# A change to a kernel

A Trainium2 kernel in raw Bass. Each change is traced through the code before it is run; then its result is given, and at the end why.

## The inputs

From the reference program:

~~~python
kernel_name = 'mk_xattn_ffn_d1_seqx_r4_a9b2b3'
~~~

The reference program's inputs, by name, type and shape:

~~~text
x: float32 [4, 512, 512]
itok_BxS_13_99985: int32 [4, 512]
ctx_2048: float32 [4, 512, 512]
L0_ffn_G: float32 [512, 8]
L0_ffn_gate_w: float32 [8, 64, 512]
L0_ffn_up_w: float32 [8, 64, 512]
L0_ffn_down_w: float32 [8, 512, 64]
L0_ffn_lora_A: float32 [8, 16, 512]
L0_ffn_lora_B: float32 [8, 512, 16]
~~~

## The kernel

This version passes the check below. Parts that the changes do not touch are left out, as marked.

~~~python
from contextlib import ExitStack
import concourse.bass as bass
from concourse import mybir
F32 = mybir.dt.float32
F32R = mybir.dt.float32r
F16 = mybir.dt.float16
I32 = mybir.dt.int32
U32 = mybir.dt.uint32
ALU = mybir.AluOpType
ACT = mybir.ActivationFunctionType
AX_X = mybir.AxisListType.X
P = 128
D = 512
KB = D // P
TOKENS = 4 * 512
TILES = TOKENS // P
E1, VOCAB = 4, 25000
STEPS = TILES + E1 - 1
E2, FE, LR = 8, 64, 16
UP = 2 * FE + LR
DK = FE + LR
EPS = 1e-5
CTX = KB * D
HALF = CTX // 2
NB = E2 - 1
CAP = TOKENS + P
DUMMY = NB * CAP
XROWS = DUMMY + P
META = 4
ROW = D + META
REC = D + 2 * META
RSTD, MEAN, GATE, DEST = range(META)
NOWHERE = 1 << 20
# ... lines 34 to 40 stand in the diff
    tokens = tiles * P - (E1 - 1) * (P - 1)
    return -(-(tokens - NB * (P - 1)) // P)
EARLY_BATCH = [2, 3]
# ... lines 44 to 50 stand in the diff
WARM = 40
def build(nc, x, token_ids, ctx_t, w_up, w_route, w_down, out):
    rows_a, rows_b = (nc.dram_tensor(n, [XROWS, ROW], F32, kind="Internal").ap() for n in ("rows_a", "rows_b"))
    sums_b = nc.dram_tensor("sums_b", [XROWS, D], F32, kind="Internal").ap()
    with ExitStack() as stack:
        def sb(name, shape, dt=F32):
            return stack.enter_context(nc.sbuf_tensor(name, shape, dt))
        def ps(name):
# ... lines 59 to 64 stand in the diff
            up_whole = whole[:, up0:down0].rearrange("p (k v f) -> p k v f", v=2, f=UP)
            down_whole = whole[:, down0:down0 + E2 * D].rearrange("p (e d) -> p e d", d=D)
        ctx_lo = sb("ctx_lo", [P, E1 * KB, D], F32R)
        up_w = sb("up_w", [P, KB * E2, 2, UP], F32R)
        down_lo = sb("down_lo", [P, E2, D], F32R)
        down_hi = sb("down_hi", [P, E2, D], F32R)
# ... lines 71 to 77 stand in the diff
        rec = sb("rec", [P, RRING, REC])
        xn = sb("xn", [P, 2, D])
        xT_hi, xT_lo = (sb(n, [P, 2, D], F32R) for n in ("xT_hi", "xT_lo"))
        x2T = sb("x2T", [P, D])
# ... lines 82 to 88 stand in the diff
        var_eps, rstd = sb("var_eps", [P, 2]), sb("rstd", [P, 2])
# ... lines 90 to 96 left out
        before = sb("before", [P, len(BATCHES), 2 * E2], F16)
# ... lines 98 to 103 left out
        col = sb("col", [P, P], I32)
        part = sb("part", [P, 1], I32)
        ident = sb("ident", [P, P])
        below, ones = sb("below", [P, P], F16), sb("ones", [P, P], F16)
        one_f = sb("one_f", [P, E2])
# ... lines 109 to 122 left out
        is_e, carry, upto, upto_own, tile_used, first_e = (
            scrap(1500 + 64 * i, E1 * TILES).rearrange("p (e c) -> p e c", c=TILES) for i in range(6))
        ids, token = (scrap(2060 + TILES * i, TILES).bitcast(I32) for i in range(2))
# ... lines 126 to 142 stand in the diff
        def rank_bank(b):
            return p_rt if b == len(BATCHES) - 1 else p_y1 if b == len(BATCHES) - 2 else p_a
        p_x, p_u, p_o = (p_xT, p_a), (p_h, p_x2T), (p_y, p_y1)
        ids_landed, route_landed = sem("ids_landed"), sem("route_landed")
        up_landed = sem("up_landed")
        down_landed = sem("down_landed")
        ctx_landed = [sem(f"ctx_landed{e}") for e in range(E1)]
# ... lines 150 to 152 left out
        slots_ready, rows_ready, fill_ready = sem("slots_ready"), sem("rows_ready"), sem("fill_ready")
# ... lines 154 to 161 left out
        ahi_ready, alo_ready, y_ready = sem("ahi_ready"), sem("alo_ready"), sem("y_ready")
        x1_ready, bn6_2_ready, mean2_ready, stats2_ready = (
            sem(n) for n in ("x1_ready", "bn6_2_ready", "mean2_ready", "stats2_ready"))
        rstd2_ready, xc_ready, x2T_ready, x2T_out = (
            sem(n) for n in ("rstd2_ready", "xc_ready", "x2T_ready", "x2T_out"))
        logits_ready, logits_out = sem("logits_ready"), sem("logits_out")
        route_step, onehot_ready, rank_ready = sem("route_step"), sem("onehot_ready"), sem("rank_ready")
        before_ready, region_ready = sem("before_ready"), sem("region_ready")
        z_ready, z_silu_ready = sem("z_ready"), sem("z_silu_ready")
        stats_put, dest_ready = sem("stats_put"), sem("dest_ready")
# ... lines 172 to 184 stand in the diff
        block = stack.enter_context(nc.Block())
# ... lines 186 to 196 left out
        def rec_slot(t):
            return t % RRING if t < LAST0 else t - LAST0
# ... lines 199 to 202 left out
        def pair_slot(s):
            n = s % ARING
            return pair_x_early[:, n, :] if n < EARLY else pair_x_late[:, n - EARLY, :]
        def pair_x_of(s):
            start = META if s < PHASE else 0
            return pair_slot(s)[:, start:start + D]
        def pair_meta(s, which):
            start = (0 if s < PHASE else D) + which
            return pair_slot(s)[:, start:start + 1]
        @block.sync
        def _(sp):
            sp.dma_start(ids, token_ids).then_inc(ids_landed, 16)
            for e in range(E1):
                if e == E1 - 1:
                    sp.wait_ge(x_landed[0], 16)
                sp.dma_start(ctx_whole[:, e * CTX:(e + 1) * CTX], ctx_t[:, e, :]).then_inc(ctx_landed[e], 16)
            sp.dma_start(route_w[:], w_route).then_inc(route_landed, 16)
            sp.wait_ge(x_landed[5], 16)
            for i in range(KB):
# ... lines 222 to 276 stand in the diff
            nc.gpsimd.memset(neg_one[:], -1.0).then_inc(half_ready, 1)
# ... lines 278 to 283 stand in the diff
                    pool.wait_ge(x1_ready, r - XRING + 1)
# ... lines 285 to 292 left out
            def inverse_deviation2(t):
                pool.wait_ge(stats2_ready, t + 1)
                nc.gpsimd.tensor_tensor(rstd2[:, t:t + 1], var_eps2[:, t:t + 1], neg_half[:],
# ... lines 296 to 301 stand in the diff
                nc.gpsimd.indirect_dma_start(
                    out=rows, out_offset=bass.IndirectOffsetOnAxis(ap=dest[:, t, phase:phase + 1], axis=0),
                    in_=rec[:, rec_slot(t), cols], in_offset=None, bounds_check=XROWS - 1, oob_is_err=False,
                ).then_inc(done[rec_slot(t)], 16)
            def split_ctx(e, half, ready):
                pool.wait_ge(ctx_hi_ready, e + 1)
                lo, whole, hi = ctx_half(e, half)
                nc.gpsimd.tensor_tensor(lo, whole, hi.bitcast(F32), ALU.subtract).then_inc(ready, 1)
            def split_lo(n):
                pool.wait_ge(w2_hi_ready, n + 1)
                whole, hi, lo = piece(n)
                nc.gpsimd.tensor_tensor(lo, whole, hi.bitcast(F32), ALU.subtract).then_inc(w2_lo_ready, 1)
# ... lines 314 to 321 stand in the diff
            nc.gpsimd.tensor_tensor(put[:, :, 0, :], put[:, :, 1, :],
                                    token_f.unsqueeze(2).broadcast_to([P, TILES, STEPS]),
                                    ALU.mult).then_inc(puts_ready, 1)
# ... lines 325 to 334 left out
            pool.wait_ge(ctx_lo_ready, 2 * E1 - 3)
# ... lines 336 to 353 stand in the diff
                    inverse_deviation(k + 3)
                if k >= 2:
# ... lines 356 to 366 stand in the diff
                store(s)
# ... lines 368 to 371 left out
            for i in range(ORING):
                pool.wait_ge(stored[i], 16 * ((PAIRS - i + ORING - 1) // ORING))
        @block.scalar
        def _(sc):
# ... lines 376 to 396 left out
            def copy_x2T(t):
                sc.wait_ge(x2T_ready, t + 1)
                nc.scalar.activation(x2T[:], p_x2T[:], ACT.Copy).then_inc(x2T_out, 1)
            def route_exp(b):
                n = BATCHES[b][1] - BATCHES[b][0]
                sc.wait_ge(z_ready, b + 1)
                nc.scalar.activation(z_silu[:, 0:n, :], z[:, 0:n, :], ACT.Silu, bias=neg_one[:]).then_inc(z_silu_ready, 1)
            def put_stats(b):
                t0, t1 = BATCHES[b]
                s0, s1 = rec_slot(t0), rec_slot(t1 - 1) + 1
                sc.wait_ge(rstd2_ready, t1)
                for at in (0, META + D):
                    nc.scalar.activation(rec[:, s0:s1, at + RSTD], rstd2[:, t0:t1], ACT.Copy)
                    last = nc.scalar.activation(rec[:, s0:s1, at + MEAN], mean_var2[:, t0:t1, 0], ACT.Copy)
                last = nc.scalar.activation(rec[:, s0:s1, REC - 1].bitcast(I32), sorted_f[:, 0, t0:t1], ACT.Copy)
                last.then_inc(stats_put, 1)
# ... lines 413 to 422 left out
            def copy_b(s):
# ... lines 424 to 426 left out
                nc.scalar.activation(up_b[:, s % 2, :], p_u[s % 2][:, UP:2 * UP], ACT.Copy,
                                     scale=pair_meta(s, RSTD)).then_inc(up_b_ready, 1)
            def gate_silu(s):
                sc.wait_ge(t2_ready, s + 1)
                if s >= 2:
                    sc.wait_ge(gated_ready, s - 1)
                nc.scalar.activation(gate2[:, s % 2, :], t2[:, s % 2, 0:FE], ACT.Silu).then_inc(gate2_ready, 1)
            def ah2(s):
# ... lines 435 to 445 stand in the diff
                if 0 <= i - 1 < PAIRS:
# ... lines 447 to 456 stand in the diff
            split_ctx_hi(E1 - 1)
            for k in range(STEPS):
# ... lines 459 to 467 left out
                for b, (t0, t1) in enumerate(BATCHES):
                    if k == t1 + 3:
                        route_exp(b)
# ... lines 471 to 476 stand in the diff
            copy_x2T(STEPS - 2)
            hi2(1)
# ... lines 479 to 500 stand in the diff
            done = {sort_step: 0, route_step: 0, list_step: 0}
            def step(ins, on=sort_step):
                done[on] += 1
                ins.then_inc(on, 1)
                dve.wait_ge(on, done[on])
# ... lines 506 to 547 left out
            for half in range(2):
                shape = [P, TILES // 2, P]
                some = slice(half * TILES // 2, (half + 1) * TILES // 2)
# ... lines 551 to 563 left out
            def split_ctx(e, half):
                dve.wait_ge(ctx_hi_ready, e + 1)
# ... lines 566 to 578 stand in the diff
                dve.wait_ge(x_landed[r % XRING], 16 * (r // XRING + 1))
                nc.vector.bn_stats(bn6[:, parity, :], xin[:, r % XRING, :]).then_inc(bn6_ready, 1)
# ... lines 581 to 598 left out
            def lo_act(r):
                dve.wait_ge(ahi_ready, r + 1)
                nc.vector.tensor_tensor(aT_lo[:], p_aT[:], aT_hi[:].bitcast(F32), ALU.subtract).then_inc(alo_ready, 1)
# ... lines 602 to 621 left out
            def choose(t):
                c = t % 2 * E2
                dve.wait_ge(logits_ready, t + 1)
                nc.vector.tensor_copy(logits[:, t, :], p_rt[:, c:c + E2]).then_inc(logits_out, 1)
                dve.wait_ge(logits_out, t + 1)
                step(nc.vector.max(top8[:, t, :], logits[:, t, :]), route_step)
                step(nc.vector.max_index(top8_at[:, t, :], top8[:, t, :], logits[:, t, :]), route_step)
            def owners(b):
# ... lines 630 to 649 left out
                dve.wait_ge(route_step, done[route_step])
# ... lines 651 to 657 stand in the diff
                dve.wait_ge(z_silu_ready, b + 1)
# ... lines 659 to 666 left out
                nc.vector.reciprocal(z_sum_inv[:, 0:n], z_sum[:, 0:n])
# ... lines 668 to 673 stand in the diff
                                             onehot[:, ts].rearrange("p t m e -> p t (m e)"), ALU.mult), route_step)
# ... lines 675 to 677 left out
                nc.vector.tensor_copy(rec[:, ss, DEST].bitcast(U32), dest[:, ts, 1]).then_inc(dest_ready, 1)
            def early_list(part):
                do = list_step
# ... lines 681 to 697 stand in the diff
                step(nc.vector.tensor_reduce(at_expert[:, 0, 0:n], past[:, 0, 0:n, :], AX_X, ALU.add), do)
                nc.vector.tensor_copy(pair_expert[:, steps], at_expert[:, 0, 0:n])
                step(nc.vector.tensor_tensor(past[:, 0, 0:n, :], past[:, 0, 0:n, :],
# ... lines 701 to 707 stand in the diff
                nc.vector.tensor_scalar(ends[:, 0, :], ends[:, 0, :], float(n), None, ALU.min)
                step(nc.vector.tensor_scalar(starts[:], starts[:], float(n), None, ALU.min), do)
                step(nc.vector.tensor_tensor(left[:, 0, :], ends[:, 0, :], starts[:], ALU.subtract), do)
# ... lines 711 to 748 stand in the diff
                                        ALU.subtract).then_inc(lo2_ready, 1)
            def combine(s):
                dve.wait_ge(up_b_ready, s + 1)
# ... lines 752 to 755 left out
            def gate_up(s):
                dve.wait_ge(gate2_ready, s + 1)
                nc.vector.tensor_tensor(t2[:, s % 2, FE:2 * FE], t2[:, s % 2, FE:2 * FE], gate2[:, s % 2, :],
                                        ALU.mult).then_inc(gated_ready, 1)
            def al2(s):
                dve.wait_ge(ah2_ready, s + 1)
                cols = slice(s % 2 * P, s % 2 * P + P)
# ... lines 763 to 780 stand in the diff
                if 0 <= i - 1 < PAIRS:
# ... lines 782 to 789 stand in the diff
            split_ctx(1, 0)
# ... lines 791 to 799 left out
            for k in range(STEPS):
# ... lines 801 to 812 left out
                if k >= 3:
# ... lines 814 to 852 stand in the diff
# ... lines 853 to 855 left out
            nc.tensor.matmul(p_rt[:, E1:2 * E1], ones[:], counts[:], start=True, stop=True).then_inc(offsets_ready, 1)
            pe.wait_ge(puts_ready, 1)
            for c in range(TILES):
                if c % (TILES // 2) == 0:
                    pe.wait_ge(onehots_ready, c // (TILES // 2) + 1)
                last = nc.tensor.matmul(p_rt[:, 0:2 * STEPS], in_lo[:, c, :], put[:, c].rearrange("p v s -> p (v s)"),
# ... lines 862 to 877 left out
            def turn_x2(t):
                pe.wait_ge(xc_ready, t + 1)
                if t >= 1:
                    pe.wait_ge(x2T_out, t)
                for i in range(KB):
                    last = nc.tensor.transpose(p_x2T[:, blk(i)], rec[:, rec_slot(t), META + i * P:META + (i + 1) * P], ident[:])
                last.then_inc(x2T_ready, 1)
            def route(t):
                c = t % 2 * E2
                pe.wait_ge(x2T_out, t + 1)
                if t == 0:
                    pe.wait_ge(route_landed, 16)
                    pe.wait_ge(rows_ready, 3)
                if t >= 1:
                    pe.wait_ge(logits_out, t)
                for i in range(KB):
                    last = nc.tensor.matmul(p_rt[:, c:c + E2], x2T[:, blk(i)], route_w[:, i * E2:(i + 1) * E2],
                                            start=(i == 0), stop=(i == KB - 1))
                last.then_inc(logits_ready, 1)
# ... lines 897 to 970 left out
            def tx(s):
                pe.wait_ge(pair_landed[s % ARING], 16 * (s // ARING + 1))
                if s < 2:
                    pe.wait_ge(xlo_ready, STEPS)
                else:
                    pe.wait_ge(lo2_ready, s - 1)
                rows = pair_x_of(s)
                for i in range(KB):
                    last = nc.tensor.transpose(p_x[s % 2][:, blk(i)], rows[:, blk(i)], ident[:])
                last.then_inc(tx_ready, 1)
# ... lines 981 to 1002 left out
            def ta(s):
                pe.wait_ge(gated_ready, s + 1)
                if s == 0:
                    pe.wait_ge(alo_ready, STEPS)
                else:
                    pe.wait_ge(al2_ready, s)
                nc.tensor.transpose(p_aT[0:DK, s % 2 * P:s % 2 * P + P], t2[:, s % 2, FE:UP], ident[:]).then_inc(ta_ready, 1)
            def down(s):
# ... lines 1011 to 1015 left out
                if s == 0:
                    pe.wait_ge(x1_ready, STEPS)
                elif s == 1:
                    pe.wait_ge(lists_ready, len(EARLY_BATCH))
                if s >= 2:
                    pe.wait_ge(pair_done, s - 1)
                to = p_o[s % 2][:]
                nc.tensor.matmul(to, aT_hi[0:DK, cols], w[0], start=True, stop=False)
                nc.tensor.matmul(to, aT_hi[0:DK, cols], w[1], start=False, stop=False)
                pe.wait_ge(al2_ready, s + 1)
                nc.tensor.matmul(to, aT_lo[0:DK, cols], w[0], start=False, stop=True).then_inc(o_ready, 1)
# ... lines 1027 to 1059 left out
            tx(0)
            l1_second(STEPS - 1)
            turn_x2(STEPS - 2)
            tx(1)
            route(STEPS - 2)
            pe.wait_ge(w2_lo_ready, PIECES)
            up(0)
            tx(2)
            turn_x2(STEPS - 1)
            up(1)
            ta(0)
            route(STEPS - 1)
            up(2)
            ta(1)
            tx(3)
            down(0)
            total(len(BATCHES) - 1)
            rank(len(BATCHES) - 1)
            tx(4)
            for i in range(3, PAIRS + 2):
                pair_iteration(i)
def kernel(x, itok_BxS_13_99985, ctx_2048, L0_ffn_G, L0_ffn_gate_w, L0_ffn_up_w, L0_ffn_down_w, L0_ffn_lora_A,
# ... lines 1082 to 1086 left out
    gate, up, lora_a = (np.asarray(a).transpose(2, 0, 1) for a in (L0_ffn_gate_w, L0_ffn_up_w, L0_ffn_lora_A))
# ... lines 1088 to 1104 left out
~~~

## The check

Each version is built for the chip and then run in the instruction-level simulator with its race detector on. The run must end, and the outputs must be finite and agree with the reference within bounds. A version can fail by a data race, a semaphore race, a deadlock, NaN or inf, wrong values, a read of memory that it has not written, or a refusal by the build. The simulator fills memory that was never written with NaN and refuses most reads of bytes that still belong to an earlier tile.

## Change 1, to the kernel above

~~~diff
--- before.py
+++ after.py
@@ -34,7 +34,8 @@
 PHASE = TILES + NB - 1
 PAIRS = 2 * PHASE
 XRING, RRING = 6, 8
-ARING, YRING, ORING = 14, 6, 6
+ARING, YRING, ORING = 14, 6, 10
+SUMS_BEHIND, FINISH_BEHIND = 8, 3
 BATCHES = [(0, 4), (4, 8), (8, 12), (12, 15), (15, 19)]
 LAST0 = BATCHES[-1][0]
 def surely_full(tiles):
@@ -44,7 +45,7 @@
 PARTS = [0] + [surely_full(BATCHES[b][1]) for b in EARLY_BATCH]
 EARLY = PARTS[-1]
 REST = PHASE - EARLY
-assert (YRING * D + (ARING - EARLY) * ROW + REC) <= E1 * CTX
+assert YRING * D + (ARING - EARLY) * ROW <= E1 * CTX and ORING * D <= E1 * CTX
 UP_PIECES = 2 * KB
 PIECES = UP_PIECES + E2
 PIECE0 = 3
@@ -59,6 +60,8 @@
             return stack.enter_context(nc.psum_tensor(name, [P, D], F32))
         def sem(name):
             return stack.enter_context(nc.semaphore(name))
+        with nc.sbuf_tensor("pair_out", [P, ORING, D], F32) as pair_out:
+            pass
         with nc.sbuf_tensor("whole", [P, E1 * CTX + KB * E2 * 2 * UP + E2 * D], F32) as whole:
             up0, down0 = E1 * CTX, E1 * CTX + KB * E2 * 2 * UP
             ctx_whole = whole[:, 0:up0]
@@ -71,7 +74,6 @@
         with ExitStack() as late:
             pair_sum = late.enter_context(nc.sbuf_tensor("pair_sum", [P, YRING, D], F32))
             pair_x_late = late.enter_context(nc.sbuf_tensor("pair_x_late", [P, ARING - EARLY, ROW], F32))
-            fill = late.enter_context(nc.sbuf_tensor("fill", [P, REC], F32))
         ctx_hi = sb("ctx_hi", [P, E1 * KB, D], F32R)
         route_w = sb("route_w", [P, KB * E2])
         xin = sb("xin", [P, XRING, D])
@@ -82,7 +84,7 @@
         act = sb("act", [P, D])
         aT_hi, aT_lo = (sb(n, [P, D], F32R) for n in ("aT_hi", "aT_lo"))
         pair_x_early = sb("pair_x_early", [P, EARLY, ROW])
-        pair_out, x1_pair = xin[:, 0:ORING, :], xn
+        fill_a, fill_b = pair_x_early[:, 0, :], pair_x_early[:, 1, :]
         up_b, t2 = sb("up_b", [P, 2, UP]), sb("t2", [P, 2, UP])
         gate2 = sb("gate2", [P, 2, FE])
         bn6, mean_var = sb("bn6", [P, 2, 6]), sb("mean_var", [P, 2, 2])
@@ -126,17 +128,20 @@
         token_f = scrap(2100, TILES)
         own, tile_start, first_own = (scrap(1900 + TILES * i, TILES) for i in range(3))
         slot, slot_lo, slot_hi = (scrap(1980 + TILES * i, TILES).bitcast(I32) for i in range(3))
-        full_from, some_from = sb("full_from", [1, TILES]), sb("some_from", [1, TILES])
-        region_row = sb("region_row", [1, 2, NB])
-        reached = sb("reached", [1, 2, NB, TILES])
-        n_tiles, left, ends, width = (sb(n, [1, 2, NB]) for n in ("n_tiles", "left", "ends", "width"))
-        starts, taken = sb("starts", [1, NB]), sb("taken", [1, 2, E2])
-        carry2 = sb("carry2", [1, 2, NB])
-        past = sb("past", [1, 2, PHASE, NB])
-        at_expert, at_row = sb("at_expert", [1, 2, PHASE]), sb("at_row", [1, 2, PHASE])
-        taken_row = sb("taken_row", [1, 1])
-        pair_expert, pair_row = sb("pair_expert", [1, PAIRS], I32), sb("pair_row", [1, PAIRS], I32)
-        fill_row = sb("fill_row", [1, 2, NB], I32)
+        full_from, some_from = sb("full_from", [P, TILES]), sb("some_from", [P, TILES])
+        region_row = sb("region_row", [P, 2, NB + 1])
+        reached = sb("reached", [P, 2, NB, TILES])
+        n_tiles, left, ends, width = (sb(n, [P, 2, NB]) for n in ("n_tiles", "left", "ends", "width"))
+        starts, taken = sb("starts", [P, NB]), sb("taken", [P, 2, E2])
+        carry2 = sb("carry2", [P, 2, NB])
+        past = sb("past", [P, 2, PHASE, NB])
+        at_expert, at_row = sb("at_expert", [P, 2, PHASE]), sb("at_row", [P, 2, PHASE])
+        taken_row = sb("taken_row", [P, 1])
+        pair_expert, pair_row = sb("pair_expert", [P, PAIRS], I32), sb("pair_row", [P, PAIRS], I32)
+        limit, limit_rise = sb("limit", [P, 2, NB + 1]), sb("limit_rise", [P, 2, NB])
+        at_limit, past_limit = sb("at_limit", [P, 2, PHASE]), sb("past_limit", [P, 2, PHASE, NB])
+        part_f, surplus = sb("part_f", [P, 1]), sb("surplus", [P, PAIRS - EARLY])
+        off_limit, dest_now = sb("off_limit", [P, PAIRS - EARLY], U32), sb("dest_now", [P, ORING], U32)
         p_xT, p_x2T, p_h, p_aT, p_y, p_rt, p_a, p_y1 = (
             ps(n) for n in ("p_xT", "p_x2T", "p_h", "p_aT", "p_y", "p_rt", "p_a", "p_y1"))
         TOTAL0 = 128
@@ -172,13 +177,14 @@
         scattered_a = [sem(f"scattered_a{i}") for i in range(RRING)]
         scattered_b = [sem(f"scattered_b{i}") for i in range(RRING)]
         total_ready, list_step, lists_ready = sem("total_ready"), sem("list_step"), sem("lists_ready")
-        filled_a, filled_b = sem("filled_a"), sem("filled_b")
+        surplus_ready, dest_taken = sem("surplus_ready"), sem("dest_taken")
+        filled = sem("filled")
         pair_landed = [sem(f"pair_landed{i}") for i in range(ARING)]
         sum_landed = [sem(f"sum_landed{i}") for i in range(YRING)]
         tx_ready, hi2_ready, lo2_ready = sem("tx_ready"), sem("hi2_ready"), sem("lo2_ready")
         u_ready, gate2_ready = sem("u_ready"), sem("gate2_ready")
-        t2_ready, gated_ready, up_b_ready, x1_back = (
-            sem(n) for n in ("t2_ready", "gated_ready", "up_b_ready", "x1_back"))
+        t2_ready, gated_ready, up_b_ready, evicted = (
+            sem(n) for n in ("t2_ready", "gated_ready", "up_b_ready", "evicted"))
         ta_ready, ah2_ready, al2_ready = sem("ta_ready"), sem("ah2_ready"), sem("al2_ready")
         o_ready, pair_done = sem("o_ready"), sem("pair_done")
         stored = [sem(f"stored{i}") for i in range(ORING)]
@@ -222,55 +228,49 @@
                 blocks = slice(i * E2, (i + 1) * E2)
                 sp.dma_start(up_whole[:, blocks, 1, :], w_up[:, blocks, :]).then_inc(up_landed, 16)
             sp.dma_start(down_whole[0:DK], w_down).then_inc(down_landed, 16)
+            sp.wait_ge(fill_ready, 1)
+            for row in (*range(0, DUMMY, CAP), DUMMY):
+                rows = slice(row, row + P)
+                sp.dma_start(rows_a[rows, :], fill_a).then_inc(filled, 16)
+                sp.dma_start(rows_b[rows, :], fill_b).then_inc(filled, 16)
+                sp.dma_start(sums_b[rows, :], fill_b[:, 0:D]).then_inc(filled, 16)
+            row_of = {}
             def load_pair(s):
                 if s >= ARING:
                     sp.wait_ge(stored[(s - ARING) % ORING], 16 * ((s - ARING) // ORING + 1))
-                row = sp.value_load(pair_row[0:1, s:s + 1], min_val=0, max_val=DUMMY)
+                row_of[s] = sp.value_load(pair_row[0:1, s:s + 1], min_val=0, max_val=DUMMY)
                 rows = rows_a if s < PHASE else rows_b
-                sp.dma_start(pair_slot(s), rows[bass.ds(row, P), :]).then_inc(pair_landed[s % ARING], 16)
+                sp.dma_start(pair_slot(s), rows[bass.ds(row_of[s], P), :]).then_inc(pair_landed[s % ARING], 16)
+                if s < PHASE:
+                    del row_of[s]
             def load_sum(s):
                 n = s - PHASE
                 if n >= YRING:
                     sp.wait_ge(pair_done, s - YRING + 1)
-                row = sp.value_load(pair_row[0:1, s:s + 1], min_val=0, max_val=DUMMY)
-                sp.dma_start(pair_sum[:, n % YRING, :], sums_b[bass.ds(row, P), :]).then_inc(sum_landed[n % YRING], 16)
-            def fill_region(phase, e):
-                row = sp.value_load(fill_row[0:1, phase, e:e + 1], min_val=0, max_val=DUMMY)
-                if phase == 0:
-                    sp.dma_start(rows_a[bass.ds(row, P), :], fill[:, 0:ROW]).then_inc(filled_a, 16)
-                else:
-                    sp.dma_start(rows_b[bass.ds(row, P), :], fill[:, META:REC]).then_inc(filled_b, 16)
-                    sp.dma_start(sums_b[bass.ds(row, P), :], fill[:, META:META + D]).then_inc(filled_b, 16)
+                sp.dma_start(pair_sum[:, n % YRING, :],
+                             sums_b[bass.ds(row_of.pop(s), P), :]).then_inc(sum_landed[n % YRING], 16)
+            sp.wait_ge(filled, 3 * 16 * (NB + 1))
             for part in range(len(EARLY_BATCH)):
                 sp.wait_ge(lists_ready, part + 1)
                 for i in range(RRING):
                     sp.wait_ge(scattered_a[i], 16 * rec_users(i, BATCHES[EARLY_BATCH[part]][1]))
                 for s in range(PARTS[part], PARTS[part + 1]):
                     load_pair(s)
-            sp.wait_ge(fill_ready, 1)
-            sp.dma_start(rows_a[DUMMY:XROWS, :], fill[:, 0:ROW]).then_inc(filled_a, 16)
-            sp.dma_start(rows_b[DUMMY:XROWS, :], fill[:, META:REC]).then_inc(filled_b, 16)
-            sp.dma_start(sums_b[DUMMY:XROWS, :], fill[:, META:META + D]).then_inc(filled_b, 16)
+            sp.wait_ge(y_ready, STEPS)
             sp.wait_ge(lists_ready, len(EARLY_BATCH) + 1)
-            for e in range(NB):
-                fill_region(0, e)
             for i in range(RRING):
                 sp.wait_ge(scattered_a[i], 16 * rec_users(i, STEPS))
-            sp.wait_ge(filled_a, 16 * (NB + 1))
-            for s in range(EARLY, PAIRS + 3):
+            for s in range(EARLY, PAIRS + SUMS_BEHIND):
                 if s == PHASE:
                     for i in range(RRING):
                         sp.wait_ge(scattered_b[i], 16 * rec_users(i, STEPS))
-                    sp.wait_ge(filled_b, 2 * 16 * (NB + 1))
                 if s < PAIRS:
                     load_pair(s)
-                if s - 3 == PHASE:
+                if s - SUMS_BEHIND == PHASE:
                     for i in range(ORING):
                         sp.wait_ge(stored[i], 16 * ((PHASE - i + ORING - 1) // ORING))
-                if s - 3 >= PHASE:
-                    load_sum(s - 3)
-                if EARLY + 2 <= s < EARLY + 2 + NB:
-                    fill_region(1, s - EARLY - 2)
+                if s - SUMS_BEHIND >= PHASE:
+                    load_sum(s - SUMS_BEHIND)
         @block.gpsimd
         def _(pool):
             nc.gpsimd.memset(neg_half[:], -0.5).then_inc(half_ready, 1)
@@ -278,6 +278,11 @@
             nc.gpsimd.iota(col[:], [[1, P]], base=0, channel_multiplier=0).then_inc(iotas_ready, 1)
             nc.gpsimd.iota(part[:], [[1, 1]], base=0, channel_multiplier=1).then_inc(iotas_ready, 1)
             nc.gpsimd.iota(token, [[1, TILES]], base=0, channel_multiplier=TILES).then_inc(iotas_ready, 1)
+            nc.gpsimd.memset(fill_a[:, 0:DEST], 0.0)
+            nc.gpsimd.memset(fill_a[:, META:ROW], 0.0)
+            nc.gpsimd.memset(fill_a[:, DEST:DEST + 1].bitcast(I32), NOWHERE)
+            nc.gpsimd.memset(fill_b[:, 0:D + DEST], 0.0)
+            nc.gpsimd.memset(fill_b[:, D + DEST:ROW].bitcast(I32), NOWHERE).then_inc(fill_ready, 1)
             pool.wait_ge(half_ready, 2)
             def gather(r):
                 if r >= XRING:
@@ -296,6 +301,8 @@
                                         ALU.pow).then_inc(rstd2_ready, 1)
             def scatter(t, phase):
                 b = next(i for i, (t0, t1) in enumerate(BATCHES) if t0 <= t < t1)
+                if t == 0:
+                    pool.wait_ge(filled, 3 * 16 * (NB + 1))
                 pool.wait_ge(dest_ready, b + 1)
                 pool.wait_ge(stats_put, b + 1)
                 rows, cols, done = ((rows_a, slice(0, ROW), scattered_a), (rows_b, slice(META, REC), scattered_b))[phase]
@@ -314,8 +321,16 @@
             def store(s):
                 pool.wait_ge(pair_done, s + 1)
                 to, last = (sums_b, XROWS - 1) if s < PHASE else (out, TOKENS - 1)
+                rows = pair_meta(s, DEST).bitcast(U32)
+                if s >= EARLY:
+                    if s == EARLY:
+                        pool.wait_ge(surplus_ready, 1)
+                    rows = dest_now[:, s % ORING:s % ORING + 1]
+                    nc.gpsimd.tensor_tensor(rows, pair_meta(s, DEST).bitcast(U32), off_limit[:, s - EARLY:s - EARLY + 1],
+                                            ALU.add).then_inc(dest_taken, 1)
+                    pool.wait_ge(dest_taken, s - EARLY + 1)
                 nc.gpsimd.indirect_dma_start(
-                    out=to, out_offset=bass.IndirectOffsetOnAxis(ap=pair_meta(s, DEST).bitcast(U32), axis=0),
+                    out=to, out_offset=bass.IndirectOffsetOnAxis(ap=rows, axis=0),
                     in_=pair_out[:, s % ORING, :], in_offset=None, bounds_check=last, oob_is_err=False,
                 ).then_inc(stored[s % ORING], 16)
             pool.wait_ge(owners_ready, 1)
@@ -336,18 +351,14 @@
             for half in range(2):
                 split_ctx(E1 - 1, half, ctx_lo_ready)
             def scatters(k):
-                for b, (t0, t1) in enumerate(BATCHES[:-1]):
+                for b, (t0, t1) in enumerate(BATCHES[:-2]):
                     if t1 + 4 <= k < t1 + 6:
                         half = k - t1 - 4
-                        if b == EARLY_BATCH[-1]:
-                            for t in range(t0, t1):
-                                scatter(t, half)
-                        else:
-                            for t in range(t0 + 2 * half, t0 + 2 * half + 2):
-                                scatter(t, 0)
-                                scatter(t, 1)
-            for k in range(STEPS + 2):
-                if 0 <= k - 2 < STEPS and k + 4 < STEPS:
+                        for t in range(t0 + 2 * half, t0 + 2 * half + 2):
+                            scatter(t, 0)
+                            scatter(t, 1)
+            for k in range(STEPS):
+                if k >= 2 and k + 4 < STEPS:
                     gather(k + 4)
                 scatters(k)
                 if k + 3 < STEPS:
@@ -356,11 +367,14 @@
                     inverse_deviation2(k - 2)
                 if PIECE0 <= k < PIECE0 + PIECES:
                     split_lo(k - PIECE0)
-            pool.wait_ge(y_ready, STEPS)
-            nc.gpsimd.memset(fill[:, 0:DEST], 0.0)
-            nc.gpsimd.memset(fill[:, META:REC - 1], 0.0)
-            nc.gpsimd.memset(fill[:, DEST:DEST + 1].bitcast(I32), NOWHERE)
-            nc.gpsimd.memset(fill[:, REC - 1:REC].bitcast(I32), NOWHERE).then_inc(fill_ready, 1)
+            t0, t1 = BATCHES[-2]
+            for t in range(t0, t1):
+                scatter(t, 0)
+            inverse_deviation2(STEPS - 2)
+            scatter(t0, 1)
+            inverse_deviation2(STEPS - 1)
+            for t in range(t0 + 1, t1):
+                scatter(t, 1)
             for t in range(*BATCHES[-1]):
                 scatter(t, 0)
             for s in range(3):
@@ -435,11 +449,12 @@
                 sc.wait_ge(ta_ready, s + 1)
                 cols = slice(s % 2 * P, s % 2 * P + P)
                 nc.scalar.activation(aT_hi[0:DK, cols], p_aT[0:DK, cols], ACT.Copy).then_inc(ah2_ready, 1)
-            def mean_back(s):
-                if s >= 2:
-                    sc.wait_ge(pair_done, s - 1)
-                nc.scalar.activation(x1_pair[:, s % 2, :], pair_x_of(s), ACT.Identity,
-                                     bias=pair_meta(s, MEAN)).then_inc(x1_back, 1)
+            def evict(s):
+                sc.wait_ge(o_ready, s + 1)
+                if s >= ORING:
+                    sc.wait_ge(stored[s % ORING], 16 * (s // ORING))
+                nc.scalar.activation(pair_out[:, s % ORING, :], p_o[s % 2][:], ACT.Identity, bias=pair_meta(s, MEAN),
+                                     scale=pair_meta(s, GATE)).then_inc(evicted, 1)
             def pair_iteration(i):
                 if i < PAIRS:
                     copy_b(i)
@@ -447,10 +462,10 @@
                     ah2(i - 1)
                 if i < PAIRS:
                     gate_silu(i)
+                if PHASE <= i - 2 < PAIRS:
+                    evict(i - 2)
                 if i + 2 < PAIRS:
                     hi2(i + 2)
-                if i < PHASE:
-                    mean_back(i)
             for e in range(E1 - 1):
                 split_ctx_hi(e)
             hi_x(0)
@@ -471,6 +486,7 @@
                         put_stats(b)
                 if PIECE0 <= k < PIECE0 + PIECES:
                     split_hi(k - PIECE0)
+            last = len(BATCHES) - 1
             hi_act(STEPS - 1)
             hi2(0)
             centre(STEPS - 2)
@@ -479,22 +495,19 @@
             copy_b(0)
             gate_silu(0)
             centre(STEPS - 1)
+            copy_x2T(STEPS - 1)
             hi2(2)
-            copy_x2T(STEPS - 1)
+            ah2(0)
             copy_b(1)
-            ah2(0)
             gate_silu(1)
-            mean_back(0)
-            mean_back(1)
+            route_exp(last)
+            put_stats(last)
+            ah2(1)
             copy_b(2)
-            ah2(1)
             gate_silu(2)
             hi2(3)
-            route_exp(len(BATCHES) - 1)
-            put_stats(len(BATCHES) - 1)
             hi2(4)
-            mean_back(2)
-            for i in range(3, PAIRS + 1):
+            for i in range(3, PAIRS + 2):
                 pair_iteration(i)
         @block.vector
         def _(dve):
@@ -566,13 +579,14 @@
                 lo, whole, hi = ctx_half(e, half)
                 nc.vector.tensor_tensor(lo, whole, hi.bitcast(F32), ALU.subtract).then_inc(ctx_lo_ready, 1)
             def constants():
-                nc.vector.tensor_scalar(full_from[:], col[0:1, 0:TILES], float(P), float(P), ALU.mult, ALU.add)
-                nc.vector.tensor_scalar(some_from[:], col[0:1, 0:TILES], float(P), None, ALU.mult)
+                nc.vector.tensor_scalar(full_from[:], col[:, 0:TILES], float(P), float(P), ALU.mult, ALU.add)
+                nc.vector.tensor_scalar(some_from[:], col[:, 0:TILES], float(P), None, ALU.mult)
                 for m in range(2):
-                    nc.vector.tensor_scalar(region_row[:, m, :], col[0:1, 0:NB], float(CAP), None, ALU.mult)
+                    nc.vector.tensor_scalar(region_row[:, m, :], col[:, 0:NB + 1], float(CAP), None, ALU.mult)
                     last = nc.vector.tensor_scalar(region_part[:, m * E2:(m + 1) * E2], col[:, 0:E2], float(-m),
                                                    float(CAP // P), ALU.add, ALU.mult)
                 last.then_inc(region_ready, 1)
+                nc.vector.tensor_copy(part_f[:], part[:])
                 step(nc.vector.memset(taken[:], 0.0))
             def statistics(r, between=None):
                 parity = r % 2
@@ -651,7 +665,7 @@
                 dve.wait_ge(rstd2_ready, t1)
                 nc.vector.tensor_tensor(z[:, 0:n, :], z[:, 0:n, :], rstd2[:, ts].unsqueeze(2).broadcast_to([P, n, E2]),
                                         ALU.mult).then_inc(z_ready, 1)
-            def places(b):
+            def pair_gates(b):
                 t0, t1 = BATCHES[b]
                 n = t1 - t0
                 ts, ss = slice(t0, t1), slice(rec_slot(t0), rec_slot(t1 - 1) + 1)
@@ -668,6 +682,10 @@
                 step(nc.vector.tensor_reduce(gate_sel[:, 0:n, :], picked[:, 0:n], AX_X, ALU.add), route_step)
                 for m, at in ((0, GATE), (1, META + D + GATE)):
                     nc.vector.tensor_tensor(rec[:, ss, at], gate_sel[:, 0:n, m], z_sum_inv[:, 0:n], ALU.mult)
+            def places(b):
+                t0, t1 = BATCHES[b]
+                n = t1 - t0
+                ts, ss = slice(t0, t1), slice(rec_slot(t0), rec_slot(t1 - 1) + 1)
                 dve.wait_ge(rank_ready, b + 1)
                 rank = rank_bank(b)[:, 0:n * 2 * E2].rearrange("p (t c) -> p t c", t=n)
                 step(nc.vector.tensor_tensor(picked[:, 0:n].rearrange("p t m e -> p t (m e)"), rank,
@@ -681,17 +699,17 @@
                 n = PARTS[part + 1] - PARTS[part]
                 steps = slice(PARTS[part], PARTS[part + 1])
                 dve.wait_ge(total_ready, part + 1)
-                count = rank_bank(EARLY_BATCH[part])[0:1, TOTAL0:TOTAL0 + NB]
+                count = rank_bank(EARLY_BATCH[part])[:, TOTAL0:TOTAL0 + NB]
                 had = taken[:, 0, :]
-                step(nc.vector.tensor_tensor(reached[:, 0], count.unsqueeze(2).broadcast_to([1, NB, TILES]),
-                                             full_from[:].unsqueeze(1).broadcast_to([1, NB, TILES]), ALU.is_ge), do)
+                step(nc.vector.tensor_tensor(reached[:, 0], count.unsqueeze(2).broadcast_to([P, NB, TILES]),
+                                             full_from[:].unsqueeze(1).broadcast_to([P, NB, TILES]), ALU.is_ge), do)
                 step(nc.vector.tensor_reduce(n_tiles[:, 0, :], reached[:, 0], AX_X, ALU.add), do)
                 step(nc.vector.tensor_tensor(left[:, 0, :], n_tiles[:, 0, :], had[:, 0:NB], ALU.subtract), do)
                 nc.vector.tensor_scalar(width[:, 0, :], n_tiles[:, 0, :], -float(P), float(CAP), ALU.mult, ALU.add)
-                step(nc.vector.tensor_tensor_scan(ends[:, 0, :], one_f[0:1, 0:NB], left[:, 0, :], 0.0,
+                step(nc.vector.tensor_tensor_scan(ends[:, 0, :], one_f[:, 0:NB], left[:, 0, :], 0.0,
                                                   ALU.mult, ALU.add), do)
-                some = [1, n, NB]
-                nc.vector.tensor_tensor(past[:, 0, 0:n, :], col[0:1, 0:n].unsqueeze(2).broadcast_to(some),
+                some = [P, n, NB]
+                nc.vector.tensor_tensor(past[:, 0, 0:n, :], col[:, 0:n].unsqueeze(2).broadcast_to(some),
                                         ends[:, 0:1, :].broadcast_to(some), ALU.is_ge)
                 nc.vector.tensor_tensor(starts[:], ends[:, 0, :], left[:, 0, :], ALU.subtract)
                 step(nc.vector.scalar_tensor_tensor(width[:, 0, :], had[:, 1:E2], float(P), width[:, 0, :], ALU.mult, ALU.add), do)
@@ -701,7 +719,7 @@
                                              width[:, 0:1, :].broadcast_to(some), ALU.mult), do)
                 nc.vector.tensor_scalar(taken_row[:], had[:, 0:1], float(P), None, ALU.mult)
                 step(nc.vector.tensor_reduce(at_row[:, 0, 0:n], past[:, 0, 0:n, :], AX_X, ALU.add), do)
-                step(nc.vector.scalar_tensor_tensor(at_row[:, 0, 0:n], col[0:1, 0:n], float(P), at_row[:, 0, 0:n],
+                step(nc.vector.scalar_tensor_tensor(at_row[:, 0, 0:n], col[:, 0:n], float(P), at_row[:, 0, 0:n],
                                                     ALU.mult, ALU.add), do)
                 nc.vector.tensor_scalar(pair_row[:, steps], at_row[:, 0, 0:n], taken_row[:], None,
                                         ALU.add).then_inc(lists_ready, 1)
@@ -711,38 +729,49 @@
                 step(nc.vector.tensor_tensor(had[:, 0:NB], had[:, 0:NB], left[:, 0, :], ALU.add), do)
             def whole_lists():
                 do = list_step
+                last = len(BATCHES) - 1
                 dve.wait_ge(total_ready, len(EARLY_BATCH) + 1)
-                count = rank_bank(len(BATCHES) - 1)[0:1, TOTAL0:TOTAL0 + 2 * (E2 + 1)].rearrange("p (m e) -> p m e", m=2)[:, :, 0:NB]
-                nc.vector.tensor_tensor(fill_row[:], count, region_row[:], ALU.add)
+                count = rank_bank(last)[:, TOTAL0:TOTAL0 + 2 * (E2 + 1)].rearrange("p (m e) -> p m e", m=2)[:, :, 0:NB]
+                each = [P, NB, TILES]
+                nc.vector.tensor_scalar(limit[:, :, 0:NB], count, -float(P), 0.0, ALU.add, ALU.max)
+                nc.vector.tensor_copy(limit[:, :, NB:NB + 1], region_row[:, :, NB:NB + 1])
                 for m in range(2):
-                    last = nc.vector.tensor_tensor(reached[:, m], count[:, m].unsqueeze(2).broadcast_to([1, NB, TILES]),
-                                                   some_from[:].unsqueeze(1).broadcast_to([1, NB, TILES]), ALU.is_gt)
-                step(last, do)
+                    step_of = nc.vector.tensor_tensor(reached[:, m], count[:, m].unsqueeze(2).broadcast_to(each),
+                                                      some_from[:].unsqueeze(1).broadcast_to(each), ALU.is_gt)
+                step(step_of, do)
+                nc.vector.tensor_tensor(limit[:, :, 0:NB], limit[:, :, 0:NB], region_row[:, :, 0:NB], ALU.add)
                 step(nc.vector.tensor_reduce(n_tiles[:], reached[:], AX_X, ALU.add), do)
+                nc.vector.tensor_tensor(limit_rise[:], limit[:, :, 1:NB + 1], limit[:, :, 0:NB], ALU.subtract)
                 step(nc.vector.tensor_tensor(left[:], n_tiles[:], taken[:, :, 0:NB], ALU.subtract), do)
                 flat2 = "p m e -> p (m e)"
                 nc.vector.tensor_scalar(width[:], n_tiles[:], -float(P), float(CAP), ALU.mult, ALU.add)
                 step(nc.vector.tensor_tensor_scan(ends[:].rearrange(flat2), carry2[:].rearrange(flat2),
                                                   left[:].rearrange(flat2), 0.0, ALU.mult, ALU.add), do)
-                every = [1, PHASE, NB]
-                for m in range(2):
-                    nc.vector.tensor_tensor(past[:, m], col[0:1, 0:PHASE].unsqueeze(2).broadcast_to(every),
-                                            ends[:, m:m + 1, :].broadcast_to(every), ALU.is_ge)
+                every = [P, 2, PHASE, NB]
+                nc.vector.tensor_tensor(past[:], col[:, 0:PHASE].unsqueeze(1).unsqueeze(3).broadcast_to(every),
+                                        ends[:].unsqueeze(2).broadcast_to(every), ALU.is_ge)
                 step(nc.vector.scalar_tensor_tensor(width[:], taken[:, :, 1:E2], float(P), width[:], ALU.mult, ALU.add), do)
                 nc.vector.tensor_scalar(taken_row[:], taken[:, 0, 0:1], float(P), None, ALU.mult)
-                step(nc.vector.tensor_reduce(at_expert[:], past[:], AX_X, ALU.add), do)
-                for m in range(2):
-                    last = nc.vector.tensor_tensor(past[:, m], past[:, m], width[:, m:m + 1, :].broadcast_to(every), ALU.mult)
-                step(last, do)
+                nc.vector.tensor_reduce(at_expert[:], past[:], AX_X, ALU.add)
+                step(nc.vector.tensor_tensor(past_limit[:], past[:], limit_rise[:].unsqueeze(2).broadcast_to(every), ALU.mult), do)
+                step(nc.vector.tensor_tensor(past[:], past[:], width[:].unsqueeze(2).broadcast_to(every), ALU.mult), do)
+                nc.vector.tensor_reduce(at_limit[:], past_limit[:], AX_X, ALU.add)
                 step(nc.vector.tensor_reduce(at_row[:], past[:], AX_X, ALU.add), do)
-                step(nc.vector.scalar_tensor_tensor(at_row[:], col[0:1, 0:PHASE].unsqueeze(1).broadcast_to([1, 2, PHASE]),
+                nc.vector.tensor_tensor(at_limit[:], at_limit[:], limit[:, :, 0:1].broadcast_to([P, 2, PHASE]), ALU.add)
+                step(nc.vector.scalar_tensor_tensor(at_row[:], col[:, 0:PHASE].unsqueeze(1).broadcast_to([P, 2, PHASE]),
                                                     float(P), at_row[:], ALU.mult, ALU.add), do)
-                nc.vector.tensor_scalar(pair_row[:, EARLY:PHASE], at_row[:, 0, 0:REST], taken_row[:], float(DUMMY),
-                                        ALU.add, ALU.min)
-                nc.vector.tensor_scalar(pair_row[:, PHASE:PAIRS], at_row[:, 1, :], float(DUMMY), None, ALU.min)
+                nc.vector.scalar_tensor_tensor(pair_row[:, EARLY:PHASE], at_row[:, 0, 0:REST], taken_row[:],
+                                               at_limit[:, 0, 0:REST], ALU.add, ALU.min)
+                step(nc.vector.tensor_tensor(pair_row[:, PHASE:PAIRS], at_row[:, 1, :], at_limit[:, 1, :], ALU.min), do)
                 nc.vector.tensor_copy(pair_expert[:, EARLY:PHASE], at_expert[:, 0, 0:REST])
                 nc.vector.tensor_scalar(pair_expert[:, PHASE:PAIRS], at_expert[:, 1, :], 1.0, float(E2 - 1), ALU.add,
                                         ALU.min).then_inc(lists_ready, 1)
+                nc.vector.scalar_tensor_tensor(surplus[:, 0:REST], at_row[:, 0, 0:REST], taken_row[:],
+                                               pair_row[:, EARLY:PHASE], ALU.add, ALU.subtract)
+                step(nc.vector.tensor_tensor(surplus[:, REST:REST + PHASE], at_row[:, 1, :], pair_row[:, PHASE:PAIRS],
+                                             ALU.subtract), do)
+                nc.vector.tensor_scalar(off_limit[:], surplus[:], part_f[:], float(NOWHERE), ALU.is_gt,
+                                        ALU.mult).then_inc(surplus_ready, 1)
             def lo2(s):
                 dve.wait_ge(hi2_ready, s + 1)
                 nc.vector.tensor_tensor(xT_lo[:, s % 2, :], p_x[s % 2][:], xT_hi[:, s % 2, :].bitcast(F32),
@@ -763,18 +792,19 @@
                 nc.vector.tensor_tensor(aT_lo[0:DK, cols], p_aT[0:DK, cols], aT_hi[0:DK, cols].bitcast(F32),
                                         ALU.subtract).then_inc(al2_ready, 1)
             def pair_finish(s):
-                if s >= ORING:
-                    dve.wait_ge(stored[s % ORING], 16 * (s // ORING))
-                dve.wait_ge(o_ready, s + 1)
+                to = pair_out[:, s % ORING, :]
                 if s < PHASE:
-                    dve.wait_ge(x1_back, s + 1)
-                    other = x1_pair[:, s % 2, :]
+                    if s >= ORING:
+                        dve.wait_ge(stored[s % ORING], 16 * (s // ORING))
+                    dve.wait_ge(o_ready, s + 1)
+                    last = nc.vector.scalar_tensor_tensor(to, p_o[s % 2][:], pair_meta(s, GATE), pair_x_of(s),
+                                                          ALU.mult, ALU.add)
                 else:
                     n = s - PHASE
+                    dve.wait_ge(evicted, n + 1)
                     dve.wait_ge(sum_landed[n % YRING], 16 * (n // YRING + 1))
-                    other = pair_sum[:, n % YRING, :]
-                nc.vector.scalar_tensor_tensor(pair_out[:, s % ORING, :], p_o[s % 2][:], pair_meta(s, GATE), other,
-                                               ALU.mult, ALU.add).then_inc(pair_done, 1)
+                    last = nc.vector.tensor_tensor(to, to, pair_sum[:, n % YRING, :], ALU.add)
+                last.then_inc(pair_done, 1)
             def pair_iteration(i):
                 if i < PAIRS:
                     combine(i)
@@ -782,8 +812,10 @@
                     al2(i - 1)
                 if i < PAIRS:
                     gate_up(i)
-                if 0 <= i - 2 < PAIRS:
+                if 0 <= i - 2 < PHASE:
                     pair_finish(i - 2)
+                if PHASE <= i - 2 - FINISH_BEHIND < PAIRS:
+                    pair_finish(i - 2 - FINISH_BEHIND)
                 if i + 2 < PAIRS:
                     lo2(i + 2)
             split_ctx(0, 0)
@@ -814,39 +846,44 @@
                     choose(k - 3)
                 for b, (t0, t1) in enumerate(BATCHES):
                     if k == t1 + 3:
-                        places(b)
+                        pair_gates(b)
+                        if k < STEPS - 1:
+                            places(b)
                 if k == BATCHES[EARLY_BATCH[0]][1] + 3:
                     early_list(0)
                 for b, (t0, t1) in enumerate(BATCHES):
                     if k == t1 + 2:
                         owners(b)
-            lo_act(STEPS - 1)
+            last = len(BATCHES) - 1
             residual(STEPS - 2)
             statistics2(STEPS - 2)
+            lo_act(STEPS - 1)
+            places(last - 1)
             lo2(0)
             early_list(1)
             choose(STEPS - 3)
-            lo2(1)
             residual(STEPS - 1)
             statistics2(STEPS - 1)
+            lo2(1)
             combine(0)
             gate_up(0)
             choose(STEPS - 2)
             lo2(2)
+            al2(0)
+            choose(STEPS - 1)
+            owners(last)
             combine(1)
-            al2(0)
             gate_up(1)
-            choose(STEPS - 1)
-            owners(len(BATCHES) - 1)
+            pair_gates(last)
+            pair_finish(0)
+            places(last)
+            al2(1)
             combine(2)
-            al2(1)
             gate_up(2)
             lo2(3)
-            pair_finish(0)
-            places(len(BATCHES) - 1)
             whole_lists()
             lo2(4)
-            for i in range(3, PAIRS + 2):
+            for i in range(3, PAIRS + 2 + FINISH_BEHIND):
                 pair_iteration(i)
         @block.tensor
         def _(pe):
~~~

### Trace

1. Hunks in order.
- Constants: `ORING` 6→10, `SUMS_BEHIND=8`, `FINISH_BEHIND=3`; asserts.
- Memory: `pair_out` is laid under `whole`; `fill` leaves `late`; `fill_a`/`fill_b` are `pair_x_early` slots 0 and 1; `x1_pair` goes. List scratch grows to P partitions, with new `limit`, `past_limit`, `surplus`, `off_limit`, `dest_now`.
- Semaphores: `surplus_ready`, `dest_taken`, `filled`, `evicted` replace `filled_a/b` and `x1_back`.
- SP: early fills, `row_of`, later sum loads.
- Pool: early memsets, index add in `store`, scatter order.
- ACT: `evict` replaces `mean_back`; prelude order.
- DVE: `constants`, `pair_gates`/`places` split, lists with limits, `pair_finish` in two forms, delayed by 3 in the second phase; prelude order.
- PE: no hunk.

2. Numbers. PHASE = 16+7-1 = 22, PAIRS = 44, STEPS = 19. `surely_full(12)` = ceil(266/128) = 3 and `surely_full(15)` = ceil(650/128) = 6, so PARTS = [0,3,6], EARLY = 6, REST = 16. Asserts: 6*512 + 8*516 = 7200 ≤ 8192, and 10*512 = 5120 ≤ 8192. Both hold.

3. `pair_out` over the context bytes. Can `pair_finish(0)` write `pair_out` while PE still reads `ctx_lo`? It waits `dve.wait_ge(o_ready, s + 1)`, and `down(0)` follows `pe.wait_ge(x1_ready, STEPS)`. The Trainium skill's tensor engine page has matmuls completing in program order, so every context matmul is over. Closed by `o_ready`.

4. Fills. Five memsets cover `fill_a` columns 0-2, 3, 4-515 and `fill_b` 0-514, 515, and the last increments `fill_ready`. Each Q7 core runs a strict FIFO, so the last one's completion covers the others. SP issues 7 regions + DUMMY = 8 rows times 3 DMAs, 384 increments, equal to `3 * 16 * (NB + 1)`. Both the first `load_pair(0)` and `scatter(0, …)` wait for that full count. Slot 0 is not reloaded under a fill's read, and real rows land after the fill. Closed.

5. Limits. For an expert with count 300: limit = region+172 and tiles sit at 0, 128, 256. The last loads at 172, surplus = 84, and partitions 0-83 get `off_limit` = NOWHERE, being rows already handled by the previous tile. For count 50: limit = region, surplus 0, and rows 50-127 hold the fill's NOWHERE. A tile past every expert has `at_expert` = 7 and loads DUMMY = 7*2176 = 15232. The values agree with the intent.

6. Index add on Pool. `rows`, the DEST word and `off_limit` are all U32 in SBUF, the exact integer add by the GPSIMD page. Does reuse of `dest_now` overtake an earlier store? At s=16, column 6 was read by store 6. Pool passes `pair_done` 17 only after DVE waited `stored[6]` ≥ 16. In the second phase `evict` carries that wait. `pool.wait_ge(dest_taken, s - EARLY + 1)` orders the DMA after the add. Closed.

7. Algebra of the mean. Phase 0 stores gate*o + centred x. Phase 1 adds `evict`'s gate*o + MEAN to the loaded sum. Together this is the old result.

8. Prelude. `pair_finish(0)` precedes `places(last)` on DVE. PE reaches `down(0)` after `up(2)`, `ta(1)` and `tx(3)`. Those need `lo2(2)`, `gate_up(1)` and `lo2(1)`, all earlier on DVE. `al2(0)` is also earlier. `choose(18)` needs `route(18)`, which follows `ta(0)`, and `gate_up(0)` is earlier. No cycle here on the printed lines.

9. Second-phase delay. DVE runs `if 0 <= i - 2 < PHASE: pair_finish(i - 2)`, so i=23 finishes pair 21 and `pair_done` stands at 22. Then `if PHASE <= i - 2 - FINISH_BEHIND < PAIRS`: i = 24, 25, 26 finish nothing, and i=27 is the first to do so, with pair 22. Its last is i=48, pair 43.

10. Who needs `pair_done` meanwhile? PE's `down(s)` is unchanged: `if s >= 2: pe.wait_ge(pair_done, s - 1)`. `down(22)` needs 21, `down(23)` needs 22, and both are reached. `down(24)` needs 23, which only `pair_finish(22)` supplies.

11. Where does PE issue `down(24)`? The body of PE's `pair_iteration` is left out. The prelude has `up(2)`, `ta(1)`, `tx(3)`, `down(0)`, and the loop runs `for i in range(3, PAIRS + 2)`, last i = 45. Its first trip must bring `up(3)`, `ta(2)`, `down(1)`, and its last must bring `down(43)`. The `down` therefore trails by exactly 2, so `down(24)` stands in trip 26, before `up(27)` and `ta(26)` of trip 27.

12. Can DVE reach `pair_finish(22)` without those? In trip 27 it first runs `combine(27)`, with `dve.wait_ge(up_b_ready, s + 1)` needing 28. ACT's `copy_b(27)` makes that from `p_u`, written by PE's `up(27)`. Next, `al2(26)` waits `ah2_ready` ≥ 27, ACT's `ah2(26)` waits `ta_ready` ≥ 27, and that comes from PE's `ta(26)`. Both lie behind `down(24)` on PE. The cycle is PE `down(24)` → `pair_done` 23 → DVE `pair_finish(22)` → `combine(27)`/`al2(26)` → PE `up(27)`/`ta(26)` → behind `down(24)`.

13. Could another increment lift `pair_done`? The printed code increments it only by `last.then_inc(pair_done, 1)` in `pair_finish`. `evict(22)` frees the bank and raises `evicted`, but PE has no wait on `evicted`; only DVE waits on it. The suspicion stands. A three-trip delay does not fit a two-bank `p_o` guarded by `pair_done`.

14. Remaining places. SP at s=30 waits for the phase 0 stores, `stored[i]` ≥ 16*ceil((22-i)/10). Pair 21 finishes at DVE trip 23, which needs loads no later than 30, so this passes. `load_sum(22)` is issued in that same trip and does not rescue `pair_finish(22)`, which is never reached. The full SBUF total cannot be formed, because allocations are left out; the scratch growth is about 2 KiB.

15. Weighing. The fills, limits, overlay and index add close. The cycle of step 12 holds on every schedule, since it is made of fixed queue orders and counters. It comes before any second-phase output. The forecast is that the run stops with PE held at `down(24)` on `pair_done` ≥ 23 while the counter stays at 22.

Verdict before the run: it deadlocks (chance of passing: 4 in 100).

### Result

The version deadlocked.

~~~text
DeadlockException: Deadlock detected!
simulate(): machine quiescent with 7 timeline(s) still parked — deadlock:
  Core 0: PE waits for DVE, DVE waits for ACT, ACT waits for PE.
  Core 0: PE is stuck at I-9485 (FusedRegOps, just before kernel.py:1060): pair_done (Sem220) is 22 and must be >= 23. DVE I-3634 (TensorTensor, kernel.py:806) would add 1, but comes 6 instructions after I-3624, where DVE is stuck; 21 more instructions would add to it.
  Core 0: DVE is stuck at I-3624 (TensorTensor, kernel.py:777): hi2_ready (Sem208) is 28 and must be >= 29. ACT I-2133 (Activation, kernel.py:436) would add 1, but comes 2 instructions after I-2130, where ACT is stuck; 15 more instructions would add to it.
  Core 0: ACT is stuck at I-2130 (EventSemaphore, just before kernel.py:456): o_ready (Sem219) is 24 and must be >= 25. PE I-7841 (Matmult, kernel.py:1063) would add 1, but comes 4 instructions after I-9485, where PE is stuck; 19 more instructions would add to it.
  Core 0: SP is stuck at I-695 (TensorLoad, kernel.py:241): stored2 (Sem223) is 32 and must be >= 48. PL I-1428 (DMACopy, kernel.py:332) would add 16, but comes 2 instructions after I-1424, where PL is stuck; 2 more instructions would add to it.
  Core 0: PL is stuck at I-1424 (TensorTensor, kernel.py:329): pair_done (Sem220) is 22 and must be >= 23. DVE I-3634 (TensorTensor, kernel.py:806) would add 1, but comes 6 instructions after I-3624, where DVE is stuck; 21 more instructions would add to it.
~~~

## Trying a fix

Steps 10 to 13 found it: PE's `pair_done` ≥ 23 at `down(24)` stays at 22. ACT's `o_ready` ≥ 25 is `evict(24)`, ahead of `hi2(28)`, so DVE already stops at `lo2(28)`. PE must wait for the bank's reader: `evict(22)`, through `evicted`, from `down(24)` on.

~~~diff
--- before.py
+++ after.py
@@ -1055,6 +1055,8 @@
                 elif s == 1:
                     pe.wait_ge(lists_ready, len(EARLY_BATCH))
-                if s >= 2:
+                if 2 <= s < PHASE + 2:
                     pe.wait_ge(pair_done, s - 1)
+                elif s >= PHASE + 2:
+                    pe.wait_ge(evicted, s - PHASE - 1)
                 to = p_o[s % 2][:]
                 nc.tensor.matmul(to, aT_hi[0:DK, cols], w[0], start=True, stop=False)
~~~

`down(22)` and `down(23)` still wait for the DVE readers of pairs 20 and 21. `down(24)` needs `evicted` ≥ 1 from ACT trip 24, and `down(43)` needs 20, from `evict(41)`. ACT trip 26 can then reach `hi2(28)`. Sum loads and stores trail far enough behind. The remaining risk is a hazard in left-out lines or a wrong value in the second phase, which the deadlock hid. A pass is likely. Chance of passing: 84 in 100.

The patched version passed the check.

The patched version passed, so the release wait was the fault and no further fault showed in the second phase; it was not run on a chip. The patch cures the fault: from `down(24)` on, PE waits for ACT's read of the same bank. `FINISH_BEHIND`, `SUMS_BEHIND`, `evict` and every other part of the change stay. The hazards feared in left-out lines did not appear under the check.

## Why change 1 failed

A wait for a free bank must be ordered after the bank's last read, and its count must be reachable without work queued behind the wait. In the second phase the last reader is ACT, by `evict`; DVE's `pair_finish` then touches only `pair_out` and `pair_sum`. Its `pair_done` still comes after the release, but so late that it depends on work behind `down(24)`. The unchanged wait was safe in the passing kernel because DVE's trip `i` finished pair `i - 2` in both phases, with no delay.

A chip would hang too: the code's semaphore waits can never be met, and the Trainium skill's page on debugging hangs names unsatisfiable waits as a cause.

The trace in hindsight. The forecast was right. Steps 9, 10 and 13 decided it. Step 12 is right that trip 27 starts with `combine(27)`, but the cycle it gives is not the one in which the run stopped. DVE parks one trip earlier, at `lo2(28)`, because ACT's `evict(24)` stands ahead of `hi2(28)`; the trace omitted that ACT link. Step 11 inferred the place of `down(24)` from a left-out PE body, and the message bears out that PE stops there. Since pairs up to 23 were multiplied, the prelude of step 8 did not block, and SP got past the wait at s=30 in step 14. The patched version's pass supports step 15 in placing the fault outside the fills, limits, overlay and index add.

To carry over. When the last read of a two-bank PSUM result moves to another engine, or the stage that signals the release is delayed, recheck the producer's bank-release wait: at the phase boundary, compare the trip that supplies its count with the trip that needs it.
